# A change to a kernel

A Trainium2 kernel in Tile for eight cores. Each change is traced through the code before it is run; then its result is given, and at the end why.

## The inputs

From the reference program:

~~~python
kernel_name = 'mk_conv_preact_d4_conv_nchw2048_r4_1588b6'
~~~

The reference program's inputs, by name, type and shape, before any split over the cores:

~~~text
x: bfloat16 [4, 512, 16, 32]
L0_conv_gate_w: bfloat16 [8, 512]
L0_conv_w1: bfloat16 [8, 1024, 512]
L0_conv_w2: bfloat16 [8, 512, 1024]
L0_conv_w3: bfloat16 [8, 1024, 512]
L1_conv_w3: bfloat16 [512, 1, 3]
L1_conv_w7: bfloat16 [512, 1, 7]
L1_conv_w15: bfloat16 [512, 1, 15]
L1_conv_w_mix: bfloat16 [32, 96]
L2_conv_w3: bfloat16 [512, 1, 3]
L2_conv_w7: bfloat16 [512, 1, 7]
L2_conv_w15: bfloat16 [512, 1, 15]
L2_conv_w_mix: bfloat16 [32, 96]
L3_conv_w3: bfloat16 [512, 1, 3]
L3_conv_w7: bfloat16 [512, 1, 7]
L3_conv_w15: bfloat16 [512, 1, 15]
L3_conv_w_mix: bfloat16 [32, 96]
~~~

## The kernel

This version passes the check below.

~~~python
import contextlib
import numpy as np
import concourse.bass as bass
from concourse import mybir
from concourse.libnrt import PhysicalAddress, get_dma_mask_from_physical, logical_to_physical_core_id
BF = mybir.dt.bfloat16
F32 = mybir.dt.float32
I32 = mybir.dt.int32
U32 = mybir.dt.uint32
ALU = mybir.AluOpType
ACT = mybir.ActivationFunctionType
AX = mybir.AxisListType
GROUPS = [list(range(8))]
NT = 2048
D = 512
F = 1024
W = 96
TL = 32
CAP = 640
LEAD = 128
HP = LEAD + CAP
TAPS = (3, 7, 15)
JB = (2, 3, 5)
JU = (6, 10, 18)
J4 = (8, 12, 20)
NN = 76
NH = 12
NTOK = 304
NWARM = 4
def input_shard_spec():
    return {}
def _consts():
    p = np.arange(128)
    cb = np.zeros((128, 512), np.float32)
    cb[:, 0:128] = np.eye(128)
    cb[:, 128:256] = (p[:, None] > p[None, :])
    cb[:, 256:384] = 1.0
    cb[:, 384:512] = p[None, :]
    cf = np.zeros((128, 193), np.float32)
    cf[80:, 136] = 1.0
    cf[:, 0:128] = (p[:, None] // 16 == p[None, :] // 16) / 16.0
    cf[:, 128:136] = np.arange(8)[None]
    cf[:, 137:193] = -(np.arange(8)[None, :] > np.arange(7)[:, None]).astype(np.float32).reshape(1, 56)
    return cb, cf
def kernel(tc, ins, outs, dbg=None):
    nc = tc.nc
    V, S, PE, GP, SY = nc.vector, nc.scalar, nc.tensor, nc.gpsimd, nc.sync
    xin = ins["x"][:, :, :, :].rearrange("b t h d -> (b t) (h d)")
    cbn, cfn = _consts()
    import ml_dtypes
    btab = nc.inline_tensor(cbn.astype(ml_dtypes.bfloat16), name="btab")
    ftab = nc.inline_tensor(cfn, name="ftab")
    import ml_dtypes
    hm = np.zeros((8, 128, NN), np.float32)
    hm[0::2, :, 0:NH] = 1e28
    htab = nc.inline_tensor(hm.reshape(8, 128 * NN).astype(ml_dtypes.bfloat16), name="htab")
    with contextlib.ExitStack() as es:
        cp = es.enter_context(tc.sbuf_pool(name="cp", bufs=1))
        wk = es.enter_context(tc.sbuf_pool(name="wk", bufs=2))
        ps = es.enter_context(tc.psum_pool(name="ps", bufs=2))
        pid_s = SY.partition_id()
        pid_v = V.partition_id()
        ET = mybir.EngineType
        es.enter_context(tc.manual_schedule(engines={ET.PE, ET.Activation, ET.DVE, ET.Pool, ET.SP}))
        def evac(eng, out, in_):
            (S.copy if eng == "S" else V.tensor_copy)(out=out, in_=in_)
        x_own = cp.tile([128, 3, D], BF, name="x_own")
        SY.dma_start(x_own[:, 1:3, :], xin[bass.ds(pid_s * 256, 256), :].rearrange("(b p) d -> p b d", p=128))
        perm = cp.tile([128, 128], BF, name="perm")
        cb = cp.tile([128, 512], BF, name="cb")
        S.dma_start(cb[:], btab[:, :])
        cf = cp.tile([128, 193], F32, name="cf")
        S.dma_start(cf[:], ftab[:, :])
        gate = cp.tile([8, D], BF, name="gate")
        SY.dma_start(gate[:], ins["L0_conv_gate_w"][:, :])
        ident, tri, ones, iot = (cb[:, 128 * i:128 * i + 128] for i in range(4))
        gsum = cf[:, 0:128]
        iota8 = cf[:, 128:136]
        junk = cp.tile([128, 512], BF, name="junk")
        V.memset(junk[:], 0.0)
        xc = [cp.tile([128, 2, HP], BF, name=f"xc{z}", tag=("Sel", "xd")[z]) for z in range(2)]
        for z in range(2):
            V.memset(xc[z][:].rearrange("p c n -> p (c n)").bitcast(F32), 0.0)
        mhalf = cp.tile([128, 4], F32, name="mhalf")
        V.memset(mhalf[:], -0.5)
        onesn = cp.tile([128, 128], BF, name="onesn")
        GP.memset(onesn[:], 1.0 / 8192.0)
        epst = cp.tile([128, 1], F32, name="epst")
        GP.memset(epst[:], 1e-5)
        actw = wk.tile([128, 1], F32, name="actw")
        S.activation(out=actw[:], in_=mhalf[:, 0:1], func=ACT.Silu)
        w1r = cp.tile([128, 8, D], BF, name="w1r", tag="rawA")
        w32r = cp.tile([128, 2, 4096], BF, name="w32r", tag="rawBC")
        w3r = w32r[:, 0].rearrange("p (b d) -> p b d", b=8)
        w2r = w32r[:, 1].rearrange("p (b f) -> p b f", b=4)
        for w_, nm in ((w1r[:], "L0_conv_w1"), (w3r, "L0_conv_w3")):
            for h in range(2):
                SY.dma_start(w_[:, 4 * h:4 * h + 4, :], ins[nm][bass.ds(pid_s, 1), 512 * h:512 * h + 512, :].rearrange("o (b p) d -> p (o b) d", p=128))
        SY.dma_start(x_own[:, 0, :], xin[bass.ds((pid_s * 256 + (NT - 128)) % NT, 128), :])
        wmix = cp.tile([32, 3, 96], BF, name="wmix")
        traw = cp.tile([128, 3, 100], BF, name="traw")
        ROFF = (0, 12, 40)
        SOFF = (0, 24, 64)
        for l in range(3):
            SY.dma_start(wmix[:, l, :], ins[f"L{l+1}_conv_w_mix"][:, :])
            for s, k in enumerate(TAPS):
                SY.dma_start(traw[:, l, ROFF[s]:ROFF[s] + 4 * k].rearrange("p (h k) -> p h k", k=k), ins[f"L{l+1}_conv_w{k}"][:, :, :].rearrange("(h p) o k -> p h (o k)", p=128))
        def late_loads():
            SY.dma_start(hold[:], xs[1][0:1, 7, 1, :])
            SY.dma_start(w2r, ins["L0_conv_w2"][bass.ds(pid_s, 1), :, :].rearrange("o (b p) f -> p (o b) f", p=128))
            SY.dma_start(hbig[:], htab[bass.ds(pid_s, 1), :].rearrange("o (p f) -> (o p) f", p=128))
        hold = cp.tile([1, W], BF, name="hold")
        hbig = cp.tile([128, NN], BF, name="hbig")
        xs = [cp.tile([128, 8, 2, W], BF, name=f"xs{z}", tag=f"xs{z}") for z in range(2)]
        xr = [cp.tile([128, 8, 2, W], BF, name=f"xr{z}", tag=f"xr{z}") for z in range(2)]
        cnts = cp.tile([128, 8], BF, name="cnts")
        cnta = cp.tile([128, 8, 8], BF, name="cnta")
        ccx = tc.collective(replica_groups=GROUPS, shared_outs=[xr[0][:], xr[1][:], cnta[:]], sems=3)
        cc = ccx.__enter__()
        RP = cp.tile([128, 4, 3, 136], BF, name="RP")
        GP.memset(RP[:], 0.0)
        Ts = {}
        TAGS = {(1, 0): "w3T", (1, 1): "w2T", (2, 0): "xs0", (2, 1): "w1T", (2, 2): "rawBC"}
        def t_alloc(l, s, eng=GP):
            T = Ts[l, s] = cp.tile([128, 16, J4[s], 32], BF, name=f"T{l}{s}", tag=TAGS.get((l, s), f"T{l}{s}"))
            eng.memset(T[:, :, 0:2, :], 0.0)
        wup = ps.tile([128, 512], F32, name="wup", tag="Y")
        def warm(n, w=512):
            for _ in range(n):
                PE.matmul(wup[:, 0:w], lhsT=junk[:, 0:128], rhs=junk[:, 0:w], start=True, stop=True)
        for a in range(4):
            V.tensor_copy(out=perm[:, 32 * a:32 * a + 32], in_=cb[:, 32 * (3 - a):32 * (3 - a) + 32])
        warm(8)
        t_alloc(0, 2)
        gT = cp.tile([128, 4, 8], BF, name="gT")
        sg = cp.tile([128, 8], F32, name="sg")
        mrn = cp.tile([128, 3, 3], F32, name="mrn")
        Mk = cp.tile([128, 3, 8], BF, name="Mk")
        Wg = cp.tile([128, 3, 8], F32, name="Wg")
        def gating(bs, first):
            n = len(bs)
            sl_ = slice(bs[0], bs[0] + n)
            def t(name, shape, dt=F32):
                return wk.tile([128, n] + shape, dt, name=f"{name}{n}", bufs=1)
            xtp = ps.tile([128, 8, 128], BF, name="xtp", tag="Y")
            for i, b in enumerate(bs):
                for c in range(4):
                    PE.transpose(xtp[:, i * 4 + c, :], x_own[:, b, 128 * c:128 * c + 128], ident)
            xT = wk.tile([128, 8, 128], BF, name="xT", bufs=1)
            me = t("me", [2])
            if first:
                gtp = ps.tile([128, 4, 8], BF, name="gtp", tag="sm")
                for c in range(4):
                    PE.transpose(gtp[:, c, :], gate[:, 128 * c:128 * c + 128], ident[0:8, 0:8])
                scr = wk.tile([128, D], BF, name="scr", bufs=1)
                S.activation(out=scr[:], in_=x_own[:, 2, :], func=ACT.Copy, scale=1.0 / D, accum_out=me[:, 1, 0:1])
                S.activation(out=scr[:], in_=x_own[:, 2, :], func=ACT.Square, scale=D ** -0.5, accum_out=me[:, 1, 1:2])
            for i in range(n):
                S.copy(out=xT[:, 4 * i:4 * i + 4, :], in_=xtp[:, 4 * i:4 * i + 4, :])
            st6 = t("st6", [6])
            mv = t("mv", [2])
            V.bn_stats(out=st6[:, 0, :], in_=x_own[:, bs[0], :])
            V.bn_aggr(out=mv[:, 0, :], in_=st6[:, 0, :])
            V.tensor_copy(out=me[:, 0:1, 0], in_=mv[:, 0:1, 0])
            V.tensor_tensor(out=me[:, 0:1, 1], in0=mv[:, 0:1, 0], in1=mv[:, 0:1, 0], op=ALU.mult)
            V.tensor_tensor(out=me[:, 0:1, 1], in0=me[:, 0:1, 1], in1=mv[:, 0:1, 1], op=ALU.add)
            if first:
                V.tensor_copy(out=gT[:], in_=gtp[:])
            yield
            gps = ps.tile([128, 2 * n], F32, name="gps", tag="sm")
            PE.matmul(gps[:], lhsT=gsum, rhs=me[:].rearrange("p b k -> p (b k)"), start=True, stop=True)
            gm = t("gm", [2])
            V.tensor_copy(out=gm[:].rearrange("p b k -> p (b k)"), in_=gps[:])
            var = t("var", [])
            V.tensor_tensor(out=var[:], in0=gm[:, :, 0], in1=gm[:, :, 0], op=ALU.mult)
            V.tensor_scalar(out=mrn[:, sl_, 0], in0=gm[:, :, 0], scalar1=-1.0, scalar2=None, op0=ALU.mult)
            V.scalar_tensor_tensor(out=var[:], in0=gm[:, :, 1], scalar=1e-5, in1=var[:], op0=ALU.add, op1=ALU.subtract)
            GP.tensor_tensor(out=mrn[:, sl_, 1], in0=var[:], in1=mhalf[:, 0:n], op=ALU.pow)
            if not first:
                yield
            else:
                GP.tensor_tensor(out=mrn[:, sl_, 2], in0=mrn[:, sl_, 0], in1=mrn[:, sl_, 1], op=ALU.mult)
                sgp = ps.tile([128, 8], F32, name="sgp", tag="sm")
                for c in range(4):
                    PE.matmul(sgp[:], lhsT=ones, rhs=gT[:, c, :], start=(c == 0), stop=(c == 3))
                V.tensor_copy(out=sg[:], in_=sgp[:])
                wpiece(w1r, w1T, 0, 0, "S")
            lg = ps.tile([128, 3, 8], F32, name="lg", tag="sm")
            for i in range(n):
                for c in range(4):
                    PE.matmul(lg[:, i, :], lhsT=xT[:, i * 4 + c, :], rhs=gT[:, c, :], start=(c == 0), stop=(c == 3))
            m8 = t("m8", [8])
            ix = t("ix", [8], U32)
            lc = t("lc", [8])
            for i, b in enumerate(bs):
                V.scalar_tensor_tensor(out=lc[:, i, :], in0=sg[:], scalar=mrn[:, b, 0:1], in1=lg[:, i, :], op0=ALU.mult, op1=ALU.add)
            for i, b in enumerate(bs):
                V.max(out=m8[:, i, :], in_=lc[:, i, :])
            for i, b in enumerate(bs):
                V.max_index(out=ix[:, i, :], in_max=m8[:, i, :], in_values=lc[:, i, :])
            yield
            tk = t("tk", [2, 8])
            V.tensor_tensor(out=tk[:], in0=iota8.unsqueeze(1).unsqueeze(1).broadcast_to([128, n, 2, 8]), in1=ix[:, :, 0:2].unsqueeze(3).broadcast_to([128, n, 2, 8]), op=ALU.is_equal)
            V.tensor_tensor(out=Mk[:, sl_, :], in0=tk[:, :, 0, :], in1=tk[:, :, 1, :], op=ALU.add)
            yield
            if not first:
                V.tensor_tensor(out=mrn[:, sl_, 2], in0=mrn[:, sl_, 0], in1=mrn[:, sl_, 1], op=ALU.mult)
            yield
            dd = t("dd", [])
            V.tensor_tensor(out=dd[:], in0=m8[:, :, 0], in1=m8[:, :, 1], op=ALU.subtract)
            V.tensor_tensor(out=dd[:], in0=dd[:], in1=mrn[:, sl_, 1], op=ALU.mult)
            th = t("th", [])
            S.activation(out=th[:], in_=dd[:], func=ACT.Tanh, scale=0.5)
            yield
            gw = t("gw", [2])
            for k in range(2):
                V.tensor_scalar(out=gw[:, :, k], in0=th[:], scalar1=0.5 - k, scalar2=0.5, op0=ALU.mult, op1=ALU.add)
            V.tensor_tensor(out=tk[:], in0=tk[:], in1=gw[:].unsqueeze(3).broadcast_to([128, n, 2, 8]), op=ALU.mult)
            V.tensor_tensor(out=Wg[:, sl_, :], in0=tk[:, :, 0, :], in1=tk[:, :, 1, :], op=ALU.add)
            yield
        w1T = cp.tile([128, 4, F], BF, name="w1T", tag="w1T")
        w3T = cp.tile([128, 4, F], BF, name="w3T", tag="w3T")
        w2T = cp.tile([128, 8, D], BF, name="w2T", tag="w2T")
        def wpiece(wr, wT, h, c2, eng):
            tp = ps.tile([128, 2, 512], BF, name="tpw", tag="A", bufs=4)
            for c in range(2):
                for j in range(4):
                    PE.transpose(tp[:, c, 128 * j:128 * j + 128], wr[:, 4 * h + j, 128 * (2 * c2 + c):128 * (2 * c2 + c) + 128], ident)
            evac(eng, wT[:, 2 * c2:2 * c2 + 2, 512 * h:512 * h + 512], tp[:])
        def w2piece(i, eng):
            tp = ps.tile([128, 1024], BF, name="tpw2", tag="Y")
            for f in range(2):
                for db in range(4):
                    PE.transpose(tp[:, 512 * f + 128 * db:512 * f + 128 * db + 128], w2r[:, db, 128 * (2 * i + f):128 * (2 * i + f) + 128], ident)
            evac(eng, w2T[:, 2 * i:2 * i + 2, :].rearrange("p f d -> p (f d)"), tp[:])
        G0 = gating([1, 2], True)
        next(G0)
        next(G0)
        xn0 = cp.tile([128, 2, D], BF, name="xn0")
        for b in range(2):
            GP.tensor_scalar(out=xn0[:, b, :], in0=x_own[:, 1 + b, :], scalar1=mrn[:, 1 + b, 1:2], scalar2=mrn[:, 1 + b, 2:3], op0=ALU.mult, op1=ALU.add)
        wpiece(w1r, w1T, 0, 1, "S")
        wpiece(w1r, w1T, 1, 0, "S")
        next(G0)
        SC = ps.tile([128, 3, 8], F32, name="SC", tag="sm")
        PE.matmul(SC[:, 1:3, :], lhsT=tri, rhs=Mk[:, 1:3, :], start=True, stop=False, skip_group_check=True)
        PE.matmul(SC[:, 1, :], lhsT=ones, rhs=Mk[:, 2, :], start=False, stop=True, skip_group_check=True)
        cntp = ps.tile([128, 8], F32, name="cntp", tag="sm")
        for b in (1, 2):
            PE.matmul(cntp[:], lhsT=ones, rhs=Mk[:, b, :], start=(b == 1), stop=(b == 2))
        S.copy(out=cnts[:], in_=cntp[:])
        inc_c = cc.remote_dma_broadcast_einops(cnta[:], cnts[:], remote_sem=cc.sems[2], repeat="R p f -> S p R f")
        wpiece(w1r, w1T, 1, 1, "S")
        sla = wk.tile([128, 2, 8], F32, name="sla", bufs=1)
        V.tensor_scalar(out=sla[:], in0=Mk[:, 1:3, :], scalar1=1000.0, scalar2=float(W - 1 - 1000), op0=ALU.mult, op1=ALU.add)
        next(G0)
        sl2 = wk.tile([128, 16, 2], BF, name="sl2", bufs=1)
        V.tensor_tensor(out=sl2[:], in0=sla[:].rearrange("p b e -> p (b e)").unsqueeze(2).broadcast_to([128, 16, 2]), in1=SC[:, 1:3, :].rearrange("p b e -> p (b e)").unsqueeze(2).broadcast_to([128, 16, 2]), op=ALU.subtract)
        P = cp.tile([128, 2, 8, W], BF, name="P", tag="P")
        for b in range(2):
            V.tensor_tensor(out=P[:, b].rearrange("p e (x y) -> p e x y", y=2),
                            in0=iot[:, 0:W].rearrange("p (x y) -> p x y", y=2).unsqueeze(1).broadcast_to([128, 8, W // 2, 2]),
                            in1=sl2[:, 8 * b:8 * b + 8, :].unsqueeze(2).broadcast_to([128, 8, W // 2, 2]), op=ALU.is_equal)
        if True:
            incs = []
            for z in range(2):
                dps = [ps.tile([128, 4 * W], F32, name="dp", tag="Y") for _ in range(2)] + [ps.tile([128, 4 * W], F32, name="dpa", tag="A", bufs=4) for _ in range(2)]
                for b in range(2):
                    for ci in range(2):
                        c = 2 * z + ci
                        for eh in range(2):
                            PE.matmul(dps[2 * ci + eh][:], lhsT=xn0[:, b, 128 * c:128 * c + 128], rhs=P[:, b, 4 * eh:4 * eh + 4, :].rearrange("p e w -> p (e w)"), start=(b == 0), stop=(b == 1))
                for ci in range(2):
                    for eh in range(2):
                        evac("SV"[eh], xs[z][:, 4 * eh:4 * eh + 4, ci, :], dps[2 * ci + eh][:].rearrange("p (e w) -> p e w", w=W))
                incs.append(cc.remote_dma_broadcast_einops(xr[z][:].rearrange("p s c w -> p s (c w)"), xs[z][:].rearrange("p s c w -> p s (c w)"), remote_sem=cc.sems[z], rearrange="R P S F -> S P R F"))
            cc.wait_inc(cc.sems[2], inc_c, acquire=[cnta[:]])
            for z in range(2):
                cc.wait_inc(cc.sems[z], incs[z], acquire=[xr[z][:]])
        ccx.__exit__(None, None, None)
        sfx = wk.tile([128, 7, 8], F32, name="sfx", bufs=1)
        V.scalar_tensor_tensor(out=sfx[:], in0=cnta[:, :, bass.ds(pid_v, 1)].rearrange("p s o -> p o s").broadcast_to([128, 7, 8]), scalar=float(W),
                               in1=cf[:, 137:193].rearrange("p (d s) -> p d s", d=7), op0=ALU.min, op1=ALU.mult)
        sfr = wk.tile([128, 7], F32, name="sfr", bufs=1)
        V.tensor_reduce(out=sfr[:], in_=sfx[:], axis=AX.X, op=ALU.add)
        qi = cp.tile([128, 7], I32, name="qi")
        V.tensor_scalar(out=qi[:], in0=sfr[:], scalar1=float(HP - 128), scalar2=0.0, op0=ALU.add, op1=ALU.max)
        late_loads()
        for b in range(4):
            for s, K in enumerate(TAPS):
                GP.tensor_copy(out=RP[:, b, :, SOFF[s]:SOFF[s] + 4 * JU[s]].rearrange("p l (h u) -> p l h u", u=JU[s])[:, :, :, b:b + K],
                               in_=traw[:, :, ROFF[s]:ROFF[s] + 4 * K].rearrange("p l (h k) -> p l h k", k=K))
        for h in range(2):
            for c2 in range(2):
                wpiece(w3r, w3T, h, c2, "SV"[c2])
        _, qv = nc.values_load_multi_w_load_instructions(qi[0:1, :], engines=(ET.DVE, ET.PE), min_val=0, max_val=HP - 128, skip_runtime_bounds_check_because="qi is clamped at 0 and is HP - 128 less a sum of counts")
        for z in range(2):
            for d in range(7, -1, -1):
                V.tensor_copy(out=xc[z][:, :, 32:HP][:, :, bass.ds(qv[d], W)] if d < 7 else xc[z][:, :, HP - W:HP], in_=xr[z][:, d])
        G1 = gating([0], False)
        next(G1)
        wsel = cp.tile([128, 4, 408, 2], BF, name="wsel")
        def taps(h4):
            tp = ps.tile([128, 512], F32, name="tapp", tag="Y")
            for b in range(4):
                PE.matmul(tp[32 * b:32 * b + 32, 0:408], lhsT=ident[:, 32 * h4:32 * h4 + 32], rhs=RP[:, b].rearrange("p l n -> p (l n)"), start=True, stop=True, skip_group_check=True)
            S.copy(out=wsel[:, h4], in_=tp[:, 0:408].unsqueeze(2).broadcast_to([128, 408, 2]))
        wmT = cp.tile([128, 3, 3, 32], BF, name="wmT")
        mp = ps.tile([128, 9, 32], F32, name="mp", tag="sm")
        for i in range(9):
            for b in range(4):
                PE.matmul(mp[32 * b:32 * b + 32, i, :], lhsT=wmix[:, i // 3, 32 * (i % 3):32 * (i % 3) + 32], rhs=ident[0:32, 0:32], start=(i == 0), stop=(i == 8), skip_group_check=True)
        S.copy(out=wmT[:].rearrange("p l i c -> p (l i) c"), in_=mp[:])
        rel = cp.tile([128, 3, 8], F32, name="rel")
        late = cp.tile([128, 3, 8], BF, name="late")
        lred = cp.tile([128, 1], F32, name="lred")
        full = cp.tile([128, 1], I32, name="full")
        yr2 = cp.tile([128, 4096], BF, name="yr2", tag="rawA")
        ys2 = cp.tile([128, 4096], BF, name="ys2", tag="w1T")
        YC = ((0, 256), (256, 128), (384, 128))
        ZC = ((0, 0), (0, 1), (1, 0), (2, 0))
        yr, ys = ([t_[:, 8 * c0:8 * (c0 + cw)].rearrange("p (e c) -> p e c", e=8) for c0, cw in YC] for t_ in (yr2, ys2))
        Sel = cp.tile([128, 8, 4, NN], BF, name="Sel", tag="Sel")
        sTb = {1: cp.tile([128, 8, 128], BF, name="sT1", tag="P"), 2: cp.tile([128, 8, 128], BF, name="sT2", tag="xs1"), 0: cp.tile([128, 8, 128], BF, name="sT0")}
        def sel_build(b, e4):
            for e in range(e4 * 4, e4 * 4 + 4):
                V.tensor_scalar(out=sTb[b][:, e, :], in0=iot, scalar1=rel[:, b, e:e + 1], scalar2=Wg[:, b, e:e + 1], op0=ALU.is_equal, op1=ALU.mult)
        def sel_piece(b, e4, eng):
            tp = ps.tile([128, 4, 128], BF, name="tp", tag="A", bufs=4)
            for k in range(4):
                PE.transpose(tp[:, k, :], sTb[b][:, e4 * 4 + k, :], ident)
            n0, n1, t0 = (0, NH, 80) if b == 0 else (NH + 32 * (b - 1), NH + 32 * b, 0)
            evac(eng, Sel[:, e4 * 4:e4 * 4 + 4, :, n0:n1], tp[:, :, t0:].rearrange("p e (n a) -> p e a n", a=4))
        t_alloc(0, 1)
        t_alloc(0, 0)
        t_alloc(1, 2)
        cch = tc.collective(replica_groups=GROUPS, shared_outs=[yr2[:]], sems=3)
        ccy = cch.__enter__()
        def t_chunks(l, eng, s, hs=range(16)):
            if (l, s) not in Ts:
                t_alloc(l, s, eng)
            T = Ts[l, s]
            for h in hs:
                r = (16 * s + h) % 3
                o0 = l * 136 + SOFF[s] + (h // 4) * JU[s]
                eng.tensor_tensor(out=T[:, h, 2:, :].rearrange("p u (x y) -> p u x y", y=2),
                                  in0=wsel[:, h % 4, o0:o0 + JU[s], :].unsqueeze(2).broadcast_to([128, JU[s], 16, 2]),
                                  in1=wmT[:, l, r, :].rearrange("p (x y) -> p x y", y=2).unsqueeze(1).broadcast_to([128, JU[s], 16, 2]), op=ALU.mult)
                yield 0.05 + 0.0176 * JU[s]
        def all_chunks(lst):
            for l, s in lst:
                yield from t_chunks(l, V, s)
        chunks = all_chunks([(0, 2), (0, 1), (0, 0), (1, 2)])
        def fill(us):
            while us > 0:
                c = next(chunks, None)
                if c is None:
                    return
                us -= c
        hT = cp.tile([128, 8, HP], BF, name="hT", tag="hT")
        HC = CAP // 2
        SB = [(1, 0), (1, 1), (2, 0), (2, 1), (0, 0), (0, 1)]
        def extra(i):
            if i == 2:
                next(G1)
            if i == 3:
                next(G1)
            if i == 4:
                next(G1)
                next(G1)
                V.tensor_scalar(out=Mk[:, 0, :], in0=Mk[:, 0, :], scalar1=cf[:, 136:137], scalar2=None, op0=ALU.mult)
                next(G0)
                next(G1)
            if i == 6:
                PE.matmul(SC[:, 0, :], lhsT=tri, rhs=Mk[:, 0, :], start=True, stop=False, skip_group_check=True)
                for b in (1, 2):
                    PE.matmul(SC[:, 0, :], lhsT=ones, rhs=Mk[:, b, :], start=False, stop=(b == 2), skip_group_check=True)
                V.tensor_scalar(out=rel[:], in0=SC[:], scalar1=-1.0, scalar2=float(TL + W - 1), op0=ALU.mult, op1=ALU.add)
                next(G0)
            if i == 7:
                next(G1)
                V.tensor_scalar(out=late[:, 0, :], in0=rel[:, 0, :], scalar1=0.0, scalar2=None, op0=ALU.is_lt)
                V.tensor_scalar(out=late[:, 1:3, :], in0=rel[:, 1:3, :], scalar1=float(TL), scalar2=None, op0=ALU.is_lt)
                V.tensor_tensor(out=late[:], in0=late[:], in1=Mk[:], op=ALU.mult)
            if i == 8:
                lsum = ps.tile([128, 24], F32, name="lsum", tag="sm")
                PE.matmul(lsum[:], lhsT=ones, rhs=late[:].rearrange("p b e -> p (b e)"), start=True, stop=True)
                tot = wk.tile([128, 8], F32, name="tot", bufs=1)
                V.tensor_reduce(out=tot[:], in_=cnta[:].rearrange("p s e -> p e s"), axis=AX.X, op=ALU.add)
                lall = wk.tile([128, 32], F32, name="lall", bufs=1)
                V.tensor_scalar(out=lall[:, 24:32], in0=tot[:], scalar1=float(CAP), scalar2=None, op0=ALU.is_gt)
                V.tensor_copy(out=lall[:, 0:24], in_=lsum[:])
                V.tensor_reduce(out=lred[:], in_=lall[:], axis=AX.X, op=ALU.add)
                V.tensor_copy(out=full[:], in_=lred[:])
            if i < 4:
                taps(i)
            if 4 <= i < 8:
                w2piece(i - 4, "SV"[i % 2])
            if 8 <= i < 14:
                sel_build(*SB[i - 8])
            if i == 4:
                list(t_chunks(2, GP, 0))
            if i == 8:
                list(t_chunks(2, GP, 2))
            if i in (5, 6, 7):
                fill(0.3)
            if i >= 13:
                fill(0.7)
        for f in range(8):
            for hh in range(2):
                pp = [ps.tile([128, HC], F32, name=f"pp{i}", tag="A", bufs=4) for i in range(2)]
                for ch in range(2):
                    for i, wT in enumerate((w1T, w3T)):
                        for c in (2 * ch, 2 * ch + 1):
                            PE.matmul(pp[i][:], lhsT=wT[:, c, 128 * f:128 * f + 128], rhs=xc[ch][:, c % 2, LEAD + HC * hh:LEAD + HC * hh + HC], start=(c == 0), stop=(c == 3))
                sl = wk.tile([128, HC], BF, name="sl", bufs=3)
                S.activation(out=sl[:], in_=pp[0][:], func=ACT.Silu)
                V.tensor_tensor(out=hT[:, f, LEAD + hh * HC:LEAD + hh * HC + HC], in0=sl[:], in1=pp[1][:], op=ALU.mult)
                extra(2 * f + hh)
        if True:
            cc = ccy
            incs = []
            yT = [cp.tile([128, 2, HP], BF, name=f"yT{i}", tag=f"xr{i}") for i in range(2)]
            for i in range(2):
                V.memset(yT[i][:, :, 0:LEAD], 0.0)
            def to_slots(c, engs):
                tp = ps.tile([128, 8, 128], BF, name="tpy", tag="Y")
                for d in range(8):
                    PE.transpose(tp[:, d, :], yT[c // 2][:, c % 2, bass.ds(qv[d], 128) if d < 7 else slice(HP - 128, HP)], ident)
                z, ci = ZC[c]
                n = 8 // len(engs)
                for i, eng in enumerate(engs):
                    evac(eng, ys[z][:, n * i:n * i + n, 128 * ci:128 * ci + 128], tp[:, n * i:n * i + n, :])
            def yexchange(z):
                incs.append(cc.remote_dma_broadcast_einops(yr[z], ys[z], remote_sem=cc.sems[z], rearrange="R P S F -> S P R F"))
            for c in range(4):
                for hh in range(2):
                    yp = ps.tile([128, HC], F32, name="yp", tag="A", bufs=4)
                    for f in range(8):
                        PE.matmul(yp[:], lhsT=w2T[:, f, 128 * c:128 * c + 128], rhs=hT[:, f, LEAD + HC * hh:LEAD + HC * hh + HC], start=(f == 0), stop=(f == 7))
                    evac("S", yT[c // 2][:, c % 2, LEAD + HC * hh:LEAD + HC * hh + HC], yp[:])
                    if hh == 0 and c:
                        to_slots(c - 1, "S" if c < 3 else "SV")
                        if c == 2:
                            t10 = t_chunks(1, GP, 0)
                            for _ in range(2):
                                next(t10)
                        if c > 1:
                            yexchange(c - 2)
                            for _ in range(8 if c == 2 else 3):
                                next(t10)
                    if c == 3 and hh == 0:
                        over = nc.values_load(full[0:1, 0:1], engines=(ET.PE, ET.Activation, ET.DVE, ET.SP, ET.Pool), min_val=0, max_val=1 << 20)
                    if 2 * c + hh < 6:
                        sel_piece(*SB[2 * c + hh], "S")
                    fill(2.1 if c < 3 else 0.4)
            to_slots(3, "S")
            yexchange(2)
            for z in range(3):
                cc.wait_inc(cc.sems[z], incs[z], acquire=[yr[z]])
        cch.__exit__(None, None, None)
        xd = cp.tile([128, 4, 384], BF, name="xd", tag="xd")
        acc = cp.tile([128, 3, D], F32, name="acc", tag="w2T")
        fb = cp.tile([128, 12, 512], BF, name="fb", tag="hT")
        wge = cp.tile([128, 3, 1], F32, name="wge")
        with tc.If(over != 0, preferred_fallthrough_block=False):
            for b in range(3):
                V.tensor_scalar(out=fb[:, 0, :], in0=x_own[:, b, :], scalar1=mrn[:, b, 1:2], scalar2=mrn[:, b, 2:3], op0=ALU.mult, op1=ALU.add)
                tp = ps.tile([128, 4, 128], BF, name="tpd", tag="Y")
                for c in range(4):
                    PE.transpose(tp[:, c, :], fb[:, 0, 128 * c:128 * c + 128], ident)
                S.copy(out=xd[:, :, 128 * b:128 * b + 128], in_=tp[:])
                V.tensor_copy(out=acc[:, b, :], in_=x_own[:, b, :])
            with tc.For_i(0, 8, 1) as e:
                V.tensor_copy(out=wge[:], in_=Wg[:, :, bass.ds(e, 1)])
                with tc.For_i(0, F, 128) as f:
                    raw = fb[:, 0:3, :]
                    wt = fb[:, 6:9, :]
                    SY.dma_start(raw[:, 0, :], ins["L0_conv_w1"][bass.ds(e, 1), bass.ds(f, 128), :].rearrange("o f d -> (o f) d"))
                    SY.dma_start(raw[:, 1, :], ins["L0_conv_w3"][bass.ds(e, 1), bass.ds(f, 128), :].rearrange("o f d -> (o f) d"))
                    SY.dma_start(raw[:, 2, :].rearrange("p (b f) -> p b f", b=4), ins["L0_conv_w2"][bass.ds(e, 1), :, bass.ds(f, 128)].rearrange("o (b p) f -> p (o b) f", p=128))
                    for k in range(3):
                        tp = ps.tile([128, 4, 128], BF, name="tpd", tag="Y")
                        for c in range(4):
                            PE.transpose(tp[:, c, :], raw[:, k, 128 * c:128 * c + 128], ident)
                        evac("SVS"[k], wt[:, k, :], tp[:].rearrange("p c f -> p (c f)"))
                    pp = [ps.tile([128, 384], F32, name=f"ppd{k}", tag="A", bufs=4) for k in range(2)]
                    for k in range(2):
                        for c in range(4):
                            PE.matmul(pp[k][:], lhsT=wt[:, k, 128 * c:128 * c + 128], rhs=xd[:, c, :], start=(c == 0), stop=(c == 3))
                    S.activation(out=fb[:, 9, 0:384], in_=pp[0][:], func=ACT.Silu)
                    V.tensor_tensor(out=fb[:, 10, 0:384], in0=fb[:, 9, 0:384], in1=pp[1][:], op=ALU.mult)
                    for b in range(3):
                        yb = ps.tile([128, 512], F32, name="yb", tag="sm")
                        PE.matmul(yb[:], lhsT=fb[:, 10, 128 * b:128 * b + 128], rhs=wt[:, 2, :], start=True, stop=True)
                        V.scalar_tensor_tensor(out=acc[:, b, :], in0=yb[:], scalar=wge[:, b, :], in1=acc[:, b, :], op0=ALU.mult, op1=ALU.add)
            for b in range(3):
                V.tensor_copy(out=x_own[:, b, :], in_=acc[:, b, :])
            V.memset(Sel[:], 0.0)
        fill(99)
        list(t_chunks(1, V, 1, range(11)))
        list(t10)
        list(t_chunks(1, GP, 1, range(11, 16)))
        S.activation(out=actw[:], in_=epst[:], func=ACT.Sqrt)
        cv5 = cp.tile([128, 4, 16, NN], BF, name="cv5", tag="hT")
        xb = cp.tile([128, 16, NN], BF, name="xb0", tag="P")
        sq = cp.tile([128, 16, NN], BF, name="sq")[:]
        def stat_tiles():
            return [ps.tile([128, NN], F32, name=f"stp{k}", tag=("sm", "Y")[k]) for k in range(2)]
        stp = stat_tiles()
        def square(xb, h0, h1, n0):
            S.activation(out=sq[:, h0:h1, n0:], in_=xb[:, h0:h1, n0:], func=ACT.Square)
        def stats(stp, xb, heads, n0, first, last):
            for k, src in ((0, xb), (1, sq)):
                for i, h in enumerate(heads):
                    PE.matmul(stp[k][:, n0:], lhsT=onesn[:], rhs=src[:, h, n0:], start=(first and k == 0 and i == 0), stop=(last and i == len(heads) - 1), skip_group_check=True)
        def halo_stats(stp, n0):
            PE.matmul(stp[1][:, n0:NN], lhsT=ones, rhs=hbig[:, n0:], start=True, stop=False, skip_group_check=True)
        identp = ident.rearrange("p (n a) -> p a n", a=4)
        xnat = cp.tile([128, 4, 4, NN], BF, name="xnat", tag="xr1")
        sqn = sq.rearrange("p (c a) n -> p c a n", a=4)
        cpts = []
        for c in range(4):
            cpt = ps.tile([128, NTOK], F32, name="cpt", tag="A", bufs=4)
            cpts.append(cpt)
            cp3 = cpt[:].rearrange("p (a n) -> p a n", a=4)
            cc_ = slice(128 * c, 128 * c + 128)
            PE.matmul(cp3[:, :, 0:NH], lhsT=x_own[:, 0, cc_], rhs=identp[:, :, 20:32], start=True, stop=False, skip_group_check=True)
            for b in range(2):
                PE.matmul(cp3[:, :, NH + 32 * b:NH + 32 * b + 32], lhsT=x_own[:, 1 + b, cc_], rhs=identp, start=False, stop=False, skip_group_check=True)
        def relayout(c, pieces, c0=None):
            c0 = c if c0 is None else c0
            for i in pieces:
                q, hh = 3 - i // 4, i % 4
                (GP.tensor_copy if c == 3 and i > 11 else S.copy if (c == 2 and i > 11) or (c == 3 and i < 10) else V.tensor_copy)(out=xb[32 * q:32 * q + 32, 4 * c0 + hh:4 * c + 4:4, :], in_=xnat[32 * hh:32 * hh + 32, c0:c + 1, 3 - q, :])
        def nstats(c):
            for k, src in ((0, xnat), (1, sqn)):
                for a in range(4):
                    PE.matmul(stp[k][:], lhsT=onesn[:], rhs=src[:, c, a, :], start=(k == 0 and c == 0 and a == 0), stop=(c == 3 and a == 3), skip_group_check=True)
        halo_stats(stp, 0)
        for c in range(4):
            z, ci = ZC[c]
            for e in range(8):
                PE.matmul(cpts[c][:], lhsT=yr[z][:, e, 128 * ci:128 * ci + 128], rhs=Sel[:, e].rearrange("p a n -> p (a n)"), start=False, stop=(e == 7), skip_group_check=True)
            evac("SVSS"[c], xnat[:, c].rearrange("p a n -> p (a n)"), cpts[c][:])
            S.activation(out=sqn[:, c].rearrange("p a n -> p (a n)"), in_=cpts[c][:], func=ACT.Square)
            if c == 1:
                relayout(1, range(16), 0)
            if c == 2:
                relayout(2, range(16))
            if c > 1:
                nstats(c - 2)
        nstats(2)
        nstats(3)
        relayout(3, (10, 11, 12, 13, 14, 15, 0, 1, 2, 3))
        list(t_chunks(2, GP, 1))
        if dbg is not None:
            SY.dma_start(dbg["x1"][:, :], xb[:].rearrange("p h n -> p (h n)"))
        def warm2():
            wt = ps.tile([128, 512], F32, name="wt", tag="Y")
            for _ in range(NWARM):
                PE.matmul(wt[:], lhsT=ident, rhs=cb[:], start=True, stop=True)
        warm2()
        for l in range(3):
            n0 = 4 * l
            nw = NN - n0
            ng = 19 - l
            red = wk.tile([128, 2, 19], F32, name="red")
            for k in range(2):
                V.tensor_reduce(out=red[:, k, l:], in_=stp[k][:, n0:].rearrange("p (g f) -> p g f", f=4), axis=AX.X, op=ALU.add)
            m2 = wk.tile([128, 19], F32, name="m2")
            S.activation(out=m2[:, l:], in_=red[:, 0, l:], func=ACT.Square)
            vv = wk.tile([128, 19], F32, name="vv")
            V.scalar_tensor_tensor(out=vv[:, l:], in0=red[:, 1, l:], scalar=1e-5, in1=m2[:, l:], op0=ALU.add, op1=ALU.subtract)
            rn = wk.tile([128, 19], F32, name="rn")
            re = wk.tile([128, 2, 19, 4], BF, name="re")
            S.copy(out=re[:, 1, l:, :], in_=red[:, 0, l:].unsqueeze(2).broadcast_to([128, ng, 4]))
            V.reciprocal(out=rn[:, l:], in_=vv[:, l:])
            if l == 0:
                relayout(3, range(4, 7))
            S.activation(out=re[:, 0, l:, :], in_=rn[:, l:].unsqueeze(2).broadcast_to([128, ng, 4]), func=ACT.Sqrt)
            if l == 0:
                relayout(3, range(7, 10))
            ref = re[:].rearrange("p k g f -> p k (g f)")
            xn = cv5[:, 2 + l % 2]
            def center(g):
                hs = slice(4 * g, 4 * g + 4)
                V.tensor_tensor(out=xn[:, hs, n0:], in0=xb[:, hs, n0:], in1=ref[:, 1, n0:].unsqueeze(1).broadcast_to([128, 4, nw]), op=ALU.subtract)
            def scale(g):
                hs = slice(4 * g, 4 * g + 4)
                V.tensor_tensor(out=xn[:, hs, n0:], in0=xn[:, hs, n0:], in1=ref[:, 0, n0:].unsqueeze(1).broadcast_to([128, 4, nw]), op=ALU.mult)
            GO = ((0, 1, 2, 3), (1, 2, 3, 0), (3, 0, 1, 2))[l]
            center(GO[0])
            scale(GO[0])
            center(GO[1])
            center(GO[2])
            scale(GO[1])
            scale(GO[2])
            center(GO[3])
            scale(GO[3])
            n1 = n0 + 4
            if l < 2:
                xb2 = cv5[:, l]
                stp = stat_tiles()
                halo_stats(stp, n1)
            else:
                xb2 = cp.tile([128, 16, NN], BF, name="xb3", tag="xr0")[:]
                of = outs[0][:, :, :, :].rearrange("b t h d -> (b t) (h d)").rearrange("(s n a) c -> n s a c", s=8, a=4)
                PIECE = ((0, 0, 64), (8, 0, 64))
                fo = [cp.tile([w, 4, 8, 32], BF, name=f"fo{i}", tag=("Sel", "xs1", "xr1")[i]) for i, (h, c, w) in enumerate(PIECE)]
                fin = [cp.tile([PIECE[i][2], 8, 1024], BF, name=f"fin{i}", tag=tag) for i, tag in enumerate(("T01", "w3T"))]
                cco = es.enter_context(tc.collective(replica_groups=GROUPS, shared_outs=[t_[:] for t_ in fin], sems=2))
                def to_tokens(i, h0, nh, c0, w, eng, tag):
                    tp = ps.tile([w, 4, 128], F32, name="tpo", tag=tag)
                    for k in range(nh):
                        PE.matmul(tp[:, k, :], lhsT=xb2[:, h0 + k, NH + c0:NH + c0 + w], rhs=perm[:], start=(k == 0), stop=(k == nh - 1), skip_group_check=True)
                    evac(eng, fo[i][:, :, h0 % 8:h0 % 8 + nh, :], tp[:, 0:nh].rearrange("p h (a d) -> p a h d", a=4))
                def send(i):
                    for arm in tc.SwitchCoreId([ET.Pool], n=256):
                        me = arm.logical % 8
                        phys = [logical_to_physical_core_id(arm.logical - me + r, arm.node_id_4) for r in range(8)]
                        masks = [get_dma_mask_from_physical(p, phys[0]) for p in phys]
                        to = PhysicalAddress.from_phys(phys[0], node_id=arm.node_id_4)
                        if me:
                            cco.remote_dma(fin[i][:, me, :], fo[i][:].rearrange("p a h d -> p (a h d)"), remote_sem=cco.sems[i], pid=to.pnc, routing_id=to.rid, dma_engine_mask=masks[me])
                        else:
                            cco.wait_entry_barrier(synchronizes=[fin[i][:, 1:, :]])
                            cco.wait_inc(cco.sems[i], sum(bin(m).count("1") for m in masks[1:]), acquire=[fin[i][:, 1:, :]])
            def conv(cv, h0, nh, c0, w, res, mid):
                first = True
                for hh in range(nh):
                    if hh == nh // 2:
                        mid()
                    h = h0 + hh
                    o = cv[:, hh, c0:c0 + w]
                    if res:
                        PE.matmul(o, lhsT=ident, rhs=xb[:, h, c0:c0 + w], start=first, stop=False, skip_group_check=True)
                        first = False
                    for i3 in range(3):
                        i_ = 3 * h + i3
                        s, hs = i_ // 16, i_ % 16
                        J = JB[s]
                        Th = Ts[l, s][:, hs, :, :].rearrange("p u d -> p (u d)")
                        for j in range(J):
                            jj = J - 1 - j
                            rhs = xn[:, hs, c0 - j:c0 + w - j]
                            PE.matmul(o, lhsT=Th[:, 128 * jj:128 * jj + 128], rhs=rhs, start=first, stop=(hh == nh - 1 and i3 == 2 and jj == 0), skip_group_check=True)
                            first = False
            def add(cv, h0, nh, c0, w):
                V.tensor_tensor(out=xb2[:, h0:h0 + nh, c0:c0 + w], in0=cv[:, :, c0:c0 + w], in1=xb[:, h0:h0 + nh, c0:c0 + w], op=ALU.add)
            if l == 2:
                SEG = ((0, 4, 4, 0, 64), (0, 0, 4, 0, 64), (1, 12, 4, 0, 64), (1, 8, 2, 0, 64), (1, 10, 2, 0, 64))
                def mid_of(k):
                    def mid():
                        if 1 <= k < 3:
                            to_tokens(*SEG[k - 1], "S", ("Y", "sm")[k % 2])
                            if k == 2:
                                send(0)
                        if k == 4:
                            to_tokens(*SEG[2], "S", "sm")
                    return mid
                for k, (i, h0, nh, c0, w) in enumerate(SEG):
                    cv = ps.tile([128, nh, NN], F32, name="cv", tag="A", bufs=4)
                    conv(cv, h0, nh, NH + c0, w, False, mid_of(k))
                    add(cv, h0, nh, NH + c0, w)
                to_tokens(*SEG[3], "V", "Y")
                to_tokens(*SEG[4], "S", "sm")
                send(1)
                break
            HG = ((12, 4), (8, 4), (4, 4), (2, 2), (0, 2)) if l else ((0, 4), (4, 4), (8, 4), (12, 2), (14, 2))
            pe_res = ((4,), (3, 4))[l]
            for g, (h0, nh) in enumerate(HG):
                cv = ps.tile([128, nh, NN], F32, name="cv", tag="A", bufs=4)
                conv(cv, h0, nh, n1, NN - n1, g in pe_res, lambda: None)
                if g in pe_res:
                    S.copy(out=xb2[:, h0:h0 + nh, n1:], in_=cv[:, :, n1:])
                    S.activation(out=sq[:, h0:h0 + nh, n1:], in_=cv[:, :, n1:], func=ACT.Square)
                else:
                    add(cv, h0, nh, n1, NN - n1)
                    square(xb2, h0, h0 + nh, n1)
                if True:
                    for gps_ in {1: ((0,),), 2: ((1,),), 4: ((2, 3), (4,))}.get(g, ()):
                        stats(stp, xb2, [h for gp in gps_ for h in range(HG[gp][0], sum(HG[gp]))], n1, gps_ == (0,), gps_ == (4,))
            warm2()
            xb = xb2
        def own(eng, i):
            h, c, w = PIECE[i]
            eng.dma_start(of[c:c + w, 0, :, 32 * h:32 * h + 256], fo[i][:].rearrange("p a h d -> p a (h d)"))
        def others(eng, i, a):
            h, c, w = PIECE[i]
            eng.dma_start(of[c:c + w, 1:, a, 32 * h:32 * h + 256], fin[i][:, 1:, 256 * a:256 * a + 256])
        for i in range(2):
            with tc.If(pid_s == 0):
                own(SY, i)
                for a in range(4):
                    others(SY, i, a)
~~~

## The check

Each version is built for the chip and then run in the instruction-level simulator with its race detector on. The run must end, and the outputs must be finite and agree with the reference within bounds. A version can fail by a data race, a semaphore race, a deadlock, NaN or inf, wrong values, a read of memory that it has not written, or a refusal by the build. The simulator fills memory that was never written with NaN and refuses most reads of bytes that still belong to an earlier tile. Tile gives a tile its slot at its first write; tiles of one tag take their slots in the order in which the code first writes them, while other ready work may be reordered; a deadlock over slots is found when the kernel is built.

## Change 1, to the kernel above

~~~diff
--- before.py
+++ after.py
@@ -27,6 +27,7 @@
 NH = 12
 NTOK = 304
 NWARM = 4
+NW1 = 4
 def input_shard_spec():
     return {}
 def _consts():
@@ -248,8 +249,8 @@
         cntp = ps.tile([128, 8], F32, name="cntp", tag="sm")
         for b in (1, 2):
             PE.matmul(cntp[:], lhsT=ones, rhs=Mk[:, b, :], start=(b == 1), stop=(b == 2))
-        S.copy(out=cnts[:], in_=cntp[:])
-        inc_c = cc.remote_dma_broadcast_einops(cnta[:], cnts[:], remote_sem=cc.sems[2], repeat="R p f -> S p R f")
+        cnt0 = cp.tile([128, 8], BF, name="cnt0")
+        S.copy(out=cnt0[:], in_=cntp[:])
         wpiece(w1r, w1T, 1, 1, "S")
         sla = wk.tile([128, 2, 8], F32, name="sla", bufs=1)
         V.tensor_scalar(out=sla[:], in0=Mk[:, 1:3, :], scalar1=1000.0, scalar2=float(W - 1 - 1000), op0=ALU.mult, op1=ALU.add)
@@ -261,6 +262,8 @@
             V.tensor_tensor(out=P[:, b].rearrange("p e (x y) -> p e x y", y=2),
                             in0=iot[:, 0:W].rearrange("p (x y) -> p x y", y=2).unsqueeze(1).broadcast_to([128, 8, W // 2, 2]),
                             in1=sl2[:, 8 * b:8 * b + 8, :].unsqueeze(2).broadcast_to([128, 8, W // 2, 2]), op=ALU.is_equal)
+        V.scalar_tensor_tensor(out=cnts[:], in0=cnt0[:], scalar=2.0, in1=cnt0[:], op0=ALU.mod, op1=ALU.add)
+        inc_c = cc.remote_dma_broadcast_einops(cnta[:], cnts[:], remote_sem=cc.sems[2], repeat="R p f -> S p R f")
         if True:
             incs = []
             for z in range(2):
@@ -297,8 +300,6 @@
         for z in range(2):
             for d in range(7, -1, -1):
                 V.tensor_copy(out=xc[z][:, :, 32:HP][:, :, bass.ds(qv[d], W)] if d < 7 else xc[z][:, :, HP - W:HP], in_=xr[z][:, d])
-        G1 = gating([0], False)
-        next(G1)
         wsel = cp.tile([128, 4, 408, 2], BF, name="wsel")
         def taps(h4):
             tp = ps.tile([128, 512], F32, name="tapp", tag="Y")
@@ -311,6 +312,11 @@
             for b in range(4):
                 PE.matmul(mp[32 * b:32 * b + 32, i, :], lhsT=wmix[:, i // 3, 32 * (i % 3):32 * (i % 3) + 32], rhs=ident[0:32, 0:32], start=(i == 0), stop=(i == 8), skip_group_check=True)
         S.copy(out=wmT[:].rearrange("p l i c -> p (l i) c"), in_=mp[:])
+        warm(NW1)
+        for h4 in range(2):
+            taps(h4)
+        G1 = gating([0], False)
+        next(G1)
         rel = cp.tile([128, 3, 8], F32, name="rel")
         late = cp.tile([128, 3, 8], BF, name="late")
         lred = cp.tile([128, 1], F32, name="lred")
@@ -372,10 +378,9 @@
                 next(G0)
                 next(G1)
             if i == 6:
-                PE.matmul(SC[:, 0, :], lhsT=tri, rhs=Mk[:, 0, :], start=True, stop=False, skip_group_check=True)
-                for b in (1, 2):
-                    PE.matmul(SC[:, 0, :], lhsT=ones, rhs=Mk[:, b, :], start=False, stop=(b == 2), skip_group_check=True)
+                PE.matmul(SC[:, 0, :], lhsT=tri, rhs=Mk[:, 0, :], start=True, stop=True, skip_group_check=True)
                 V.tensor_scalar(out=rel[:], in0=SC[:], scalar1=-1.0, scalar2=float(TL + W - 1), op0=ALU.mult, op1=ALU.add)
+                V.tensor_tensor(out=rel[:, 0, :], in0=rel[:, 0, :], in1=cnts[:], op=ALU.subtract)
                 next(G0)
             if i == 7:
                 next(G1)
@@ -392,20 +397,20 @@
                 V.tensor_copy(out=lall[:, 0:24], in_=lsum[:])
                 V.tensor_reduce(out=lred[:], in_=lall[:], axis=AX.X, op=ALU.add)
                 V.tensor_copy(out=full[:], in_=lred[:])
+            if i < 2:
+                taps(i + 2)
             if i < 4:
-                taps(i)
+                list(t_chunks(2, GP, 0, range(i, 16, 4)))
             if 4 <= i < 8:
-                w2piece(i - 4, "SV"[i % 2])
+                w2piece(i - 4, "S")
             if 8 <= i < 14:
                 sel_build(*SB[i - 8])
             if i == 4:
-                list(t_chunks(2, GP, 0))
-            if i == 8:
                 list(t_chunks(2, GP, 2))
-            if i in (5, 6, 7):
-                fill(0.3)
-            if i >= 13:
-                fill(0.7)
+            if 2 <= i < 8:
+                fill(0.5)
+            if i >= 14:
+                fill(0.8)
         for f in range(8):
             for hh in range(2):
                 pp = [ps.tile([128, HC], F32, name=f"pp{i}", tag="A", bufs=4) for i in range(2)]
@@ -441,19 +446,19 @@
                     evac("S", yT[c // 2][:, c % 2, LEAD + HC * hh:LEAD + HC * hh + HC], yp[:])
                     if hh == 0 and c:
                         to_slots(c - 1, "S" if c < 3 else "SV")
-                        if c == 2:
+                        if c == 1:
                             t10 = t_chunks(1, GP, 0)
-                            for _ in range(2):
+                            for _ in range(4):
                                 next(t10)
                         if c > 1:
                             yexchange(c - 2)
-                            for _ in range(8 if c == 2 else 3):
+                            for _ in range(5 if c == 2 else 3):
                                 next(t10)
                     if c == 3 and hh == 0:
                         over = nc.values_load(full[0:1, 0:1], engines=(ET.PE, ET.Activation, ET.DVE, ET.SP, ET.Pool), min_val=0, max_val=1 << 20)
                     if 2 * c + hh < 6:
                         sel_piece(*SB[2 * c + hh], "S")
-                    fill(2.1 if c < 3 else 0.4)
+                    fill(1.6 if c < 3 else 0.4)
             to_slots(3, "S")
             yexchange(2)
             for z in range(3):
@@ -498,9 +503,10 @@
                 V.tensor_copy(out=x_own[:, b, :], in_=acc[:, b, :])
             V.memset(Sel[:], 0.0)
         fill(99)
-        list(t_chunks(1, V, 1, range(11)))
         list(t10)
-        list(t_chunks(1, GP, 1, range(11, 16)))
+        t11 = t_chunks(1, GP, 1)
+        for _ in range(8):
+            next(t11)
         S.activation(out=actw[:], in_=epst[:], func=ACT.Sqrt)
         cv5 = cp.tile([128, 4, 16, NN], BF, name="cv5", tag="hT")
         xb = cp.tile([128, 16, NN], BF, name="xb0", tag="P")
@@ -553,6 +559,7 @@
         nstats(2)
         nstats(3)
         relayout(3, (10, 11, 12, 13, 14, 15, 0, 1, 2, 3))
+        list(t11)
         list(t_chunks(2, GP, 1))
         if dbg is not None:
             SY.dma_start(dbg["x1"][:, :], xb[:].rearrange("p h n -> p (h n)"))
~~~

### Trace

1. The hunks, in diff order.
- `NW1 = 4`: a new constant.
- The counts go from `cntp` to a new bf16 tile `cnt0`; the copy into `cnts` and the `cnta` broadcast (semaphore 2) leave this place.
- After `P` is built, `cnts` is written by a V op with `mod` and `add`, and the broadcast follows.
- `G1` and its first `next` leave their place; after `mp` (tag `sm`) come `warm(NW1)` on `wup` (tag `Y`), `taps(0)`, `taps(1)`, then `G1`.
- extra(6): `SC[:, 0, :]` gets one matmul, and `cnts` is subtracted from `rel[:, 0, :]`.
- extra: `taps(i + 2)` for i < 2; `T20` chunks (tag `xs0`) spread over i = 0..3; `w2piece` evacuates on S; `T22` (tag `rawBC`) moves from i = 8 to i = 4; fills change.
- The y phase: `t10` (tag `w3T`) starts at c = 1; fill amounts change.
- Tail: `T11` (tag `w2T`) is built wholly on GP, 8 steps before and the rest after the relayout.

2. New count arithmetic. `(cnt0 mod 2) + cnt0` rounds up to even: 63 gives 64, 64 stays 64. A core holds 256 tokens, so `cnt0` is at most 256, exact in bf16, and so is the rounded value. All operands lie in SBUF on VectorE. `cnt0` is written by `S.copy` from `cntp` before the V op reads it, and `cnts` is written before the broadcast reads it. The broadcast and `wait_inc(cc.sems[2], inc_c, ...)` are still one pair, the broadcast issued before the z broadcasts. This closes.

3. Do padded counts misplace tokens? `sl2` puts a core's last token at slot 95, so its tokens are right-aligned. For core 7 with 63 tokens, the window of `xc` fills 672..767 and tokens sit at 705..767. Core 6 ends at 768 − 64 = 704, exclusive, so column 704 keeps core 7's empty slot, which is zero because `P` has no one there. A zero column yields zero through Silu and the product. The copies run d = 7 down to 0, each lower core overwriting only columns left of the padded run. A count of 95 becomes 96, still inside W. Column starts stay in range because `qi` is clamped at 0. No misplacement.

4. Halo ranks. The old `SC[:, 0]` added the own count through `ones` with `Mk[:, 1]` and `Mk[:, 2]`. Now `rel[:, 0]` = 127 − tri·Mk0 − `cnts`. The previous core's last token sits in the column just left of the own padded run, position 127 − 64 = 63 for a count of 63. The formula gives 127 − 0 − 64 = 63. They agree. `start=True` on `SC[:, 0, :]` clears bits of the bank, not the data in `SC[:, 1:3]`, as the Trainium skill's PSUM page states, and nothing accumulates there afterwards. The overflow test on `tot` becomes slightly more cautious, and the fallback is complete anyway.

5. `warm(NW1)`. The lines are `wup = ps.tile([128, 512], F32, name="wup", tag="Y")` and, in `warm`, `PE.matmul(wup[:, 0:w], ...)`. No new tile is made; the call writes the tile first written by `warm(8)` near the start. In the old code `warm(8)` held the only accesses to `wup`, so its slot came free at once. A tile's release depends on all of its accessors, and the four new matmuls are now among them. Pool `ps` has `bufs=2`, and `Y` takes that default. What else of tag `Y` is first written between the two calls?

6. By hand, slots Y0 and Y1. `warm(8)` gives Y0 to `wup`. `G0` writes `xtp` in Y1; S copies it to `xT`, so Y1 is freed. Then z = 0 of the exchange makes `dps`: two `dp` tiles of tag `Y` and two `dpa` tiles of tag `A`. The loops run b, ci, eh:
- b = 0, ci = 0, eh = 0 writes `dps[0]`, with `start=True` and `stop=False`: it takes Y1.
- b = 0, ci = 0, eh = 1 writes `dps[1]`, which needs a third `Y` slot while Y0 still belongs to `wup`.

Could `dps[0]` be freed first? Its readers are the `evac` lines, which need the b = 1 matmul with `stop=(b == 1)`. That matmul comes after `dps[1]`'s b = 0 matmul on PE.

7. Could PE reach the releasing work in another order? The kernel enters `tc.manual_schedule(engines={ET.PE, ...})`, with PE in the set, so PE's instructions keep the order written. The order is `warm(8)`, ..., `dps[1]` b = 0, ..., `dps[0]` b = 1, ..., `mp`, `warm(4)`. `dps[1]` waits either for `wup`, whose last accessor is `warm(4)` behind it on PE, or for `dps[0]`, whose finishing matmul is also behind it. Both ways out stand behind the blocked instruction: a cycle of slots. The banks offer no spare either: `A` 4 + `Y` 2 + `sm` 2 = 8, the whole of PSUM, as the skill's PSUM page gives 8 banks per partition.

8. `T22` at i = 4. Its first write on GP waits for `w32r`, whose last readers are `w2piece(0..3)` at i = 4..7 on PE. Do those need GP work issued after the memset? The only GP op of `G1`, the `pow`, is in the second `next`, at i = 2; `T20` is finished at i = 3; the later `G1` steps run on V and S. PE can proceed, so GP only waits. No second cycle arises here.

9. Remaining moves. `taps` 0 and 1 precede the loop, 2 and 3 come at i = 0 and 1; chunk i uses `wsel[:, h % 4]` with h % 4 = i, so each is written before use. `T20` takes `xs0`, whose last readers are the `xs[0]` sends. `t10` advances 4 + 5 + 3 = 12 of 16, then `list(t10)` ends it; its slot `w3T` is last read in the first FFN stage. `t11` runs 8, then `list(t11)` gives the rest before layer 1 reads `T11`; `acc` of the same tag is last touched inside the If. These hold.

10. Weighing. The even-padding arithmetic is consistent, and the moved tap builds are ordered. The late second use of `wup` keeps one of two `Y` slots through the exchange, which needs two for `dps[0]` and `dps[1]`. With PE in written order this is met on every schedule, before any data is computed, so the forecast is a slot deadlock found when the kernel is built.

Verdict before the run: it deadlocks (chance of passing: 7 in 100).

### Result

The version deadlocked.

~~~text
concourse.bass_interp.DeadlockException: Deadlock detected!
Tile dp_316 (needed by I-320, InstMatmult from kernel.py::275) is waiting for a slot of tag 'Y' of pool 'ps' (bufs=2); all of that tag's slots are held by dp_315, wup_166.
If the tiles on a line above must be live at the same time, raise bufs= for their tag or give some of them another tag.
Core 0, ins I-321, InstMatmult from kernel.py::275 deadlocked waiting for instruction I-320, InstMatmult from kernel.py::275 to start in instruction I-321
Core 0, ins I-322, InstMatmult from kernel.py::275 deadlocked waiting for instruction I-321, InstMatmult from kernel.py::275 to start in instruction I-322
Core 0, ins I-326, InstMatmult from kernel.py::275 deadlocked waiting for instruction I-325, InstMatmult from kernels/tile_own_7
~~~

## Trying a fix

Steps 5 to 7 found this. `dp_315` and `dp_316` are step 6's `dps[0]` and `dps[1]` of z = 0; I-320, the matmul at line 275, asks for the third `Y` slot while `wup_166` is held through `warm(NW1)`. A repair can give each `warm` call its own tile, as `warm2` has.

~~~diff
--- before.py
+++ after.py
@@ -126,6 +126,6 @@
             T = Ts[l, s] = cp.tile([128, 16, J4[s], 32], BF, name=f"T{l}{s}", tag=TAGS.get((l, s), f"T{l}{s}"))
             eng.memset(T[:, :, 0:2, :], 0.0)
-        wup = ps.tile([128, 512], F32, name="wup", tag="Y")
         def warm(n, w=512):
+            wup = ps.tile([128, 512], F32, name="wup", tag="Y")
             for _ in range(n):
                 PE.matmul(wup[:, 0:w], lhsT=junk[:, 0:128], rhs=junk[:, 0:w], start=True, stop=True)
~~~

The tile of `warm(8)` now ends with its own matmuls, so both `Y` slots serve `dps`. The second tile is first written after all `dp` tiles, whose evacuations need nothing behind it, and is released before `taps(1)` needs its slot. `ps` stays at 8 banks. What remains untested behind the deadlock is the even count with `ALU.mod`, the halo ranks and the wait of `T22` on `w2piece`; the recount finds them sound, so a pass is likely. Chance of passing: 88 in 100.

The patched version stopped with an error in the simulator.

~~~text
concourse.bass_interp.WorkerFailure: Worker process crashed during simulation: 1 (exit code 1), 2 (exit code 1), 3 (exit code 1), 4 (exit code 1), 5 (exit code 1), 6 (exit code 1), 7 (exit code 1), 8 (exit code 1)
Worker 1 raised NotImplementedError: DVE TensorScalarPtr wait:S[Activation_88]>=9 out=[dt.bfloat16@cnts_159_set:[[8, 128], [1, 8]]] in=[dt.bfloat16@cnt0_294_set:[[8, 128], [1, 8]], 2, dt.bfloat16@cnt0_294_set:[[8, 128], [1, 8]]] op0=AluOpType.mod reverse0=False op1=AluOpType.add reverse1=False apply_transpose=False is_tensor_scalar_addr=False is_scalar_tensor_tensor=True is_tensor_tensor_scan=False negate_second_output=False  update:S[DVE_88]++1 layer=timed_kernel: mod has no VectorE implementation on trn2 (neuron-cc rejects it); use GpSimd
(The other workers' errors are in this exception's `raised`, and on stderr.)
~~~

### A second try, on top of the first

The run shows the slot deadlock gone and a fault that it hid. Worker 1 raised NotImplementedError for the DVE TensorScalarPtr that reads `cnt0_294_set` and writes `cnts_159_set`: `mod` has no VectorE implementation on trn2. That is change 1's `V.scalar_tensor_tensor` line with `op0=ALU.mod`; step 2 recounted its arithmetic, not its support. It is the only printed use of `mod`. A repair must still round each count up to even. With `cnt0` in fp32, adding 0.5 and then 2^24 reaches a range where fp32 values lie 2 apart: 63.5 goes to 64, 64.5 to 64, 65.5 to 66, never a tie. Subtracting 2^24 is exact. This keeps the rounding on VectorE with `add` alone and needs no further tile.

~~~diff
--- before.py
+++ after.py
@@ -250,5 +250,5 @@
         for b in (1, 2):
             PE.matmul(cntp[:], lhsT=ones, rhs=Mk[:, b, :], start=(b == 1), stop=(b == 2))
-        cnt0 = cp.tile([128, 8], BF, name="cnt0")
+        cnt0 = cp.tile([128, 8], F32, name="cnt0")
         S.copy(out=cnt0[:], in_=cntp[:])
         wpiece(w1r, w1T, 1, 1, "S")
@@ -263,5 +263,6 @@
                             in0=iot[:, 0:W].rearrange("p (x y) -> p x y", y=2).unsqueeze(1).broadcast_to([128, 8, W // 2, 2]),
                             in1=sl2[:, 8 * b:8 * b + 8, :].unsqueeze(2).broadcast_to([128, 8, W // 2, 2]), op=ALU.is_equal)
-        V.scalar_tensor_tensor(out=cnts[:], in0=cnt0[:], scalar=2.0, in1=cnt0[:], op0=ALU.mod, op1=ALU.add)
+        V.tensor_scalar(out=cnt0[:], in0=cnt0[:], scalar1=0.5, scalar2=16777216.0, op0=ALU.add, op1=ALU.add)
+        V.tensor_scalar(out=cnts[:], in0=cnt0[:], scalar1=-16777216.0, scalar2=None, op0=ALU.add)
         inc_c = cc.remote_dma_broadcast_einops(cnta[:], cnts[:], remote_sem=cc.sems[2], repeat="R p f -> S p R f")
         if True:
~~~

Both instructions use the `add` form that the kernel already runs on VectorE. Counts are at most 256, so 256.5 is exact and the even result fits bf16 in `cnts`, which is complete before the broadcast. The fp32 `cnt0` holds 32 bytes of data a partition against 16. Everything behind this instruction is still unrun, the halo ranks and the moved `T20` and `T22` above all; their recount holds, so a pass remains likely. Chance of passing: 87 in 100.

The patched version passed the check.

The run confirms that both faults are gone and that values agree for the check's inputs; the patched version was not run on a chip. The first patch cures the slot deadlock and the second the unsupported operation, and neither gives up any part of the change: counts are still rounded up to even on VectorE, by two instructions in place of one. The first try's "the recount finds them sound" was false for `ALU.mod`. No run tested the moved `T20` and `T22` alone.

## Why change 1 failed

A tile's release depends on all its accessors; this comes from the Tile description. A tile made once outside a helper therefore holds its slot until the helper's last call has run. The passing kernel was protected by calling `warm` once only.

The second fault has its own rule, which the simulator's message states: `mod` has no VectorE implementation on trn2. The passing kernel had no `mod`. The deadlock came first and hid it, because the instruction could not be simulated before the slots were settled.

On a chip. The build stops while the instructions are being ordered, so no program exists and nothing reaches a chip.

The trace in hindsight. Steps 5 to 7 hold and decided the first run. Step 7 read written order from the name `manual_schedule`, whose definition is not printed; the first message's chain bears it out. The final pass supports the outcome of steps 8 and 9, whose lines the patched version keeps. Step 8 was wrong that the later `G1` steps run on V and S only: the one at i = 3 also runs the `lg` matmuls on PE, but these need no GP work issued after the memset of `T22`, so its conclusion stands. Step 2's rounding holds as arithmetic, but it said "This closes" after checking only values, memory and order, and never whether VectorE has `mod`. The trace named no second fault.

To carry over. When a change calls a helper again that writes a tile made once outside it, check how long that tile now holds its slot. Count the tag's slots for every tile first written between the two calls, on an engine that keeps the written order. When a change brings in a new ALU operation, check also that the engine has it.
